# A change to a kernel

A Trainium2 kernel in raw Bass. Each change is traced through the code before it is run; then its result is given, and at the end why.

## The inputs

The reference program's inputs, by name, type and shape:

~~~text
x: float32 [3125, 256]
src: int32 [103125]
dst: int32 [103125]
edge_type_500: int32 [103125]
L0_gnn_mask_embed: float32 [256]
L0_gnn_Wl: float32 [3, 256, 256]
L0_gnn_Wr: float32 [3, 256, 256]
L0_gnn_b: float32 [3, 256]
L0_gnn_gamma: float32 [3, 256]
L0_gnn_beta: float32 [3, 256]
L0_gnn_rmean: float32 [3, 256]
L0_gnn_rvar: float32 [3, 256]
L0_ffn_gate_w: float32 [256, 16]
L0_ffn_gate_b: float32 [16]
L0_ffn_w1: float32 [16, 256, 512]
L0_ffn_b1: float32 [16, 512]
L0_ffn_w2: float32 [16, 512, 256]
L0_ffn_b2: float32 [16, 256]
L0_ffn_gamma: float32 [256]
L0_ffn_beta: float32 [256]
L1_gnn_relation_emb: float32 [500, 256]
L1_gnn_msg_w: float32 [4, 64, 64]
L1_gnn_msg_b: float32 [4, 64]
L1_gnn_upd_w: float32 [4, 64, 64]
L1_gnn_upd_b: float32 [4, 64]
L1_gnn_gate_w: float32 [1, 256]
L1_gnn_gate_b: float32 [1]
L1_ffn_Wr: float32 [256, 8]
L1_ffn_br: float32 [8]
L1_ffn_ln_g: float32 [8, 256]
L1_ffn_ln_b: float32 [8, 256]
L1_ffn_W1: float32 [8, 256, 1024]
L1_ffn_b1: float32 [8, 1024]
L1_ffn_W2: float32 [8, 1024, 256]
L1_ffn_b2: float32 [8, 256]
~~~

## The kernel

This version passes the check below. Parts that the changes do not touch are left out, as marked.

~~~python
from contextlib import ExitStack, contextmanager
import numpy as np
import concourse.bass as bass
from concourse import mybir
ALU = mybir.AluOpType
ACT = mybir.ActivationFunctionType
AX = mybir.AxisListType
F32 = mybir.dt.float32
BF16 = mybir.dt.bfloat16
I32 = mybir.dt.int32
I16 = mybir.dt.int16
F8 = mybir.dt.float8e4
U32 = mybir.dt.uint32
P = 128
N, E, D = 3125, 103125, 256
NT = -(-N // P)
TAIL = N - (NT - 1) * P
NP = NT * P
KD = D // P
J = 5
NJ = NT // J
EPS = 1e-5
EDGE_TILES = -(-E // (4 * P)) * 4
EDGE_ROWS = EDGE_TILES * P + 1024
# ... lines 25 to 28 left out
G = 2
GE = G * P
GROUPS = groups_for(NT, GE)
SW = 16
STRIPS = -(-N // SW)
SPANS = 8
DEEP = 5
LARGEST = DEEP * P
CODES = NT * SW
BATCH_S, BATCHES_S = 7, 28
WIDE = 512
assert BATCH_S * BATCHES_S == STRIPS and CODES <= 512 and GROUPS <= WIDE and STRIPS <= 256
BLOCK = 2 * P
BLOCKS = EDGE_TILES * P // BLOCK
EDGES_AT = NT - 1
PARTS, PER_PART = 101, 4
EVEN = PARTS // 16 * 16
SLOTS, BANKS, LAG, HOT = 12, 6, 2, 6
HALVES, PER_HALF = 2 * BLOCKS, 2 * PER_PART
# ... lines 48 to 53 left out
RT = -(-RELATIONS // P)
# ... lines 55 to 65 left out
        self.engine, self.sem, self.base, self.n = engine, sem, 0, 0
# ... lines 67 to 90 left out
    def sb(self, name, shape, dt=F32):
        return self.ctx.enter_context(self.nc.sbuf_tensor(name, shape, dt))
    def ps(self, name, shape, dt=F32):
        return self.ctx.enter_context(self.nc.psum_tensor(name, shape, dt))
    def sem(self, name):
        self.sems.append(self.ctx.enter_context(self.nc.semaphore(name)))
        return self.sems[-1]
# ... lines 98 to 103 left out
        self.room, self.size, self.at = room, size, 0
    def sb(self, name, shape, dt=F32):
        count = int(np.prod(shape[1:]))
        words = count if dt in (F32, I32) else -(-count // 2)
        assert self.at + words <= self.size, (name, self.at, words)
        ap = self.room[0:shape[0], self.at:self.at + words]
        self.at += words
        if dt != F32:
            ap = ap.bitcast(dt)
        ap = ap[:, 0:count]
        if len(shape) == 3:
            ap = ap.rearrange("p (a b) -> p a b", a=shape[1])
        elif len(shape) == 4:
            ap = ap.rearrange("p (a b d) -> p a b d", a=shape[1], b=shape[2])
        return ap
# ... lines 119 to 123 left out
    c.before = c.sb("before", [P, P])
# ... lines 125 to 154 left out
def prepare_edges(nc, c, I, edges, records, r_table, relation_rows, room):
    bits = SW.bit_length() - 1
# ... lines 157 to 160 left out
    with Core(nc) as k:
# ... lines 162 to 164 left out
        rel, raw, prod = k.sb("rel", [P, RT, W1]), k.sb("rel_raw", [P, RT, D]), k.sb("rel_prod", [P, RT, D])
        gw, gb, gate = k.sb("rel_gw", [P, D]), k.sb("rel_gb", [P, 1]), k.sb("rel_gate", [P, RT])
# ... lines 167 to 188 left out
        before = k.ps("edges_before", [P, 512])
        total = k.ps("edges_total", [P, 512])
        s_edges, s_link, s_rec, s_stored, s_falls, s_fell, s_flag, s_iota, s_count, s_prefix, s_pos, s_order, s_gate = (
# ... lines 192 to 194 left out
        s_clear, s_rel_in, s_gates, s_sigmoid, s_rel, s_wide, s_none, s_alive, s_x = (k.sem(f"prep_{x}") for x in (
            "clear", "rel_in", "gates", "sigmoid", "rel", "wide", "none", "alive", "x"))
        with nc.Block() as block:
            @block.sync
            def _(sp):
# ... lines 200 to 210 left out
                sp.dma_start(relation_rows[last_row:EDGE_ROWS, :].rearrange("(p k) c -> p k c", p=P), none_rows[:, :, :]).then_inc(s_stored, 16)
# ... lines 212 to 215 left out
                sp.wait_ge(s_rel, 1)
                sp.dma_start(r_table.rearrange("(t p) d -> p t d", p=P), rel[:, :, :]).then_inc(s_stored, 16)
                sp.wait_ge(s_stored, 80)
            @block.scalar
            def _(act):
                act.wait_ge(s_gates, 1)
                nc.scalar.activation(gate[:, :], gate[:, :], ACT.Sigmoid).then_inc(s_sigmoid, 1)
# ... lines 223 to 226 left out
            def _(pe):
# ... lines 228 to 231 left out
                nc.tensor.matmul(total[:, 0:STRIPS], c.ones[:, :], counts[:, 0:STRIPS], start=True, stop=True).then_inc(s_prefix, 1)
            @block.vector
            def _(dve):
# ... lines 235 to 249 left out
                v.tensor_scalar(gate[:, :], gate[:, :], gb[:, 0:1], None, ALU.add).then_inc(s_gates, 1)
# ... lines 251 to 319 left out
                v.tensor_tensor(rel[:, :, 0:D], raw[:, :, :], bc(gate[:, :].unsqueeze(2), [P, RT, D]), ALU.mult)
                v.tensor_copy(rel[:, :, D], gate[:, :]).then_inc(s_rel, 1)
            @block.gpsimd
            def _(pool):
# ... lines 324 to 330 left out
                unsorted = pool.value_load(c.flags[0:1, 0:1], min_val=0, max_val=1)
                pool.dma_start(edges[last_row:EDGE_ROWS, :].rearrange("(p k) c -> p (k c)", p=P),
                               given[last_row:EDGE_ROWS, :].rearrange("(p k) c -> p (k c)", p=P)).then_inc(s_copy, 16)
                with pool.If(unsorted):
                    pool.wait_ge(s_pos, 1)
                    with pool.Fori(0, EDGE_TILES // SCAT) as i:
                        pool.tensor_copy(slot_pos[:, :], pos_i[:, bass.ds(i * SCAT, SCAT)]).then_inc(s_gate, 1)
                        pool.tensor_copy(slot_edge[:, :, :], ed[:, bass.ds(i * SCAT, SCAT), :]).then_inc(s_gate, 1)
                        pool.wait_ge(s_gate, i * 4 + 2)
                        pool.sem_inc(s_gate, 1)
# ... lines 341 to 344 left out
                        pool.sem_inc(s_gate, 1)
# ... lines 346 to 352 left out
def edge_blocks(nc, c, loads, relation):
    bits = P.bit_length() - 1
    with Core(nc) as k:
# ... lines 356 to 358 left out
        at = k.sb("eb_at", [1, 3, EDGES_AT], I32)
# ... lines 360 to 368 left out
        src_out = k.sb("eb_src", [P, HALVES + EDGES_AT], I32)
        near_out = k.sb("eb_near", [P, HALVES + EDGES_AT])
# ... lines 371 to 374 left out
        s_lists, s_link, s_row, s_near, s_turn, s_spread, s_out, s_saved, s_more, s_pick = (k.sem(f"eb_{x}") for x in (
            "lists", "link", "row", "near", "turn", "spread", "out", "saved", "more", "pick"))
        work = RelationRows(nc, c, k, "re", *relation)
        with nc.Block() as block:
# ... lines 379 to 382 left out
            def _(act):
                work.store(act, 0, work.pairs)
                work.stored(act)
            @block.sync
            def _(sp):
                rows_of = c.lists.rearrange("a (n b e) -> a n b e", n=PARTS, b=PER_HALF)
                for parts in (slice(0, EVEN), slice(EVEN, PARTS)):
                    for a in range(2):
                        sp.dma_start(both[parts, a, :, :], rows_of[a, parts, :, :]).then_inc(s_lists, 16)
                sp.wait_ge(s_lists, 64)
# ... lines 393 to 399 stand in the diff
                sp.dma_start(c.tab["b_src_d"], src_out[:, :]).then_inc(s_saved, 16)
                sp.dma_start(c.tab["b_near_d"], near_out[:, :]).then_inc(s_saved, 16)
                sp.wait_ge(s_tables, 1)
                for name in ("g_base", "g_start", "g_tile"):
                    sp.dma_start(c.tab[name + "_d"], c.tab[name][:, :]).then_inc(s_saved, 16)
                sp.wait_ge(s_saved, 16 * 7)
                sp.wait_ge(s_more, 16 * len(loads))
            @block.vector
# ... lines 408 to 414 stand in the diff
                st.link(v.tensor_copy(row_of[:, 1, :], at[:, 2, :]))
                v.tensor_scalar(row_of[:, 1, :], row_of[:, 1, :], 0.0, float(1 << 21), ALU.is_equal, ALU.mult).then_inc(s_row, 1)
                dve.wait_ge(s_lists, 64)
                st.link(v.tensor_copy(first_i[:, 0, :], both[:, 1, :, 0]))
                st.link(v.tensor_scalar(first_i[:, 1, :], first_i[:, 0, :], bits, None, ALU.arith_shift_right))
                st.link(v.tensor_scalar_min(first_i[:, 1, :], first_i[:, 1, :], NT))
                st.link(v.tensor_copy(base[:, :], first_i[:, 1, :]))
                st.link(v.tensor_scalar_mul(base[:, :], base[:, :], float(P)))
                v.tensor_tensor(near[:, :, :], bc(base[:, :].unsqueeze(2), [PARTS, PER_HALF, P]), both[:, 1, :, :], ALU.subtract).then_inc(s_near, 1)
                dve.wait_ge(s_spread, 1)
# ... lines 425 to 432 left out
                for q in range(4):
                    out = src_out if q < 2 else near_out
                    view = out[:, 0:HALVES].rearrange("p (n b) -> p b n", b=PER_HALF)[:, (q % 2) * PER_PART:(q % 2 + 1) * PER_PART, :]
                    v.tensor_copy(view, turned[:, q, 0:BLOCKS].rearrange("p (b n) -> p b n", b=PER_PART))
                dve.wait_ge(s_turn, 2)
                v.tensor_copy(src_out[:, HALVES:], extra[:, 0:EDGES_AT])
                v.tensor_tensor(near_out[:, HALVES:], shift[:, :], extra[:, 32:32 + EDGES_AT], ALU.subtract).then_inc(s_out, 1)
# ... lines 440 to 445 left out
                st.link(v.tensor_scalar(col_i[:, 1:2], col_i[:, 0:1], size_bits, size_bits, ALU.arith_shift_right, ALU.logical_shift_left))
# ... lines 447 to 454 left out
                v.tensor_scalar_mul(c.tab["g_base"][:, :], cls[:, 0:GROUPS], float(P))
                v.tensor_scalar_mul(c.tab["g_tile"][:, 1:1 + GROUPS], cls[0:1, 0:GROUPS], 1.0)
                v.memset(c.tab["g_tile"][:, 0:1], NT)
                st.link(v.scalar_tensor_tensor(start_f[:, :], c.wide_iota[0:1, 0:GROUPS], float(GE), pos[0:1, 0:GROUPS], ALU.mult, ALU.add))
                v.tensor_scalar_min(c.tab["g_start"][:, :], start_f[:, :], float(EDGE_TILES * P)).then_inc(s_tables, 1)
            @block.tensor
            def _(pe):
# ... lines 462 to 467 left out
                for q in range(4):
                    for b in range(PER_PART):
                        half = (q % 2) * PER_PART + b
                        src = both[:, 0, half, :] if q < 2 else near[:, half, :]
# ... lines 472 to 486 left out
def group_table(v, st, per, per_i, n, size):
    st.link(v.tensor_scalar_add(per[:, 1, 0:n], per[:, 0, 0:n], float(size - 1)))
    st.link(v.tensor_copy(per_i[:, 0, 0:n], per[:, 1, 0:n]))
    bits = size.bit_length() - 1
    st.link(v.tensor_scalar(per_i[:, 1, 0:n], per_i[:, 0, 0:n], bits, bits, ALU.arith_shift_right, ALU.logical_shift_left))
    st.link(v.tensor_copy(per[:, 1, 0:n], per_i[:, 1, 0:n]))
    st.link(v.tensor_tensor(per[:, 4, 0:n], per[:, 0, 0:n], per[:, 1, 0:n], ALU.subtract))
    st.link(v.tensor_scalar_mul(per[:, 1, 0:n], per[:, 1, 0:n], 1.0 / size))
    st.link(v.memset(per[:, 2, 0:n], 0.0))
    st.link(v.tensor_tensor_scan(per[:, 3, 0:n], per[:, 1, 0:n], per[:, 2, 0:n], 0.0, ALU.add, ALU.add))
    st.link(v.tensor_tensor(per[:, 5, 0:n], per[:, 3, 0:n], per[:, 1, 0:n], ALU.subtract))
    st.link(v.tensor_scalar_mul(per[:, 5, 0:n], per[:, 5, 0:n], float(size)))
# ... lines 499 to 504 stand in the diff
        gap = k.sb(f"{name}_gap", [P, HOT, 2, P])
        onehot = k.sb(f"{name}_onehot", [P, HOT, 2, P])
# ... lines 507 to 514 stand in the diff
                for kernel in kernels:
                    kernel.load(act)
                def places(n):
                    g = n
                    act.wait_ge(s_sum, g + (SLOTS + 2 - HOT))
                    for t in range(2):
                        last = nc.scalar.activation(gap[:, n % HOT, t, :], c.iota[:, 0:P], ACT.Abs, bias=c.tab["b_near"][:, bass.ds(g * 2 + t, 1)])
# ... lines 522 to 532 stand in the diff
            def _(sp):
                for n in range(BLOCKS):
# ... lines 535 to 546 stand in the diff
                    pool.wait_ge(s_sum, (n + 2))
                    pool.sem_inc(s_gate, 1)
# ... lines 549 to 562 stand in the diff
                        return half - HALVES + 1
                    return nc.s_assert_within(dve.value_load(c.tab["b_tile"][0:1, at:at + 1]), 0, NT,
                                              skip_runtime_bounds_check_because="b_tile holds node numbers over 128, clipped to NT")
                def add(n):
                    tiles = [tile_of(2 * (n - LAG) + t) for t in range(2)]
                    dve.wait_ge(s_sum, n + (SLOTS + 2 - LAG))
                    for t in range(2):
                        dve.wait_ge(s_acc, 2 * n + t + BANKS)
                        here = acc[:, bass.ds(tiles[t], 1), 0:used].rearrange("p a d -> p (a d)")
                        v.tensor_tensor(here, here, sums[:, (2 * (n - LAG) + t) % BANKS, 0:used], ALU.add).then_inc(s_acc, 1)
                v.memset(c.tab["b_tile"][:, 0:2 * LAG], NT).then_inc(s_acc, 1)
# ... lines 574 to 583 stand in the diff
                    add(n)
            @block.tensor
            def _(pe):
# ... lines 587 to 602 stand in the diff
    with Core(nc) as k:
        gate, gate_bias = k.sb(f"{name}_gate", [P, KD, ne]), k.sb(f"{name}_gate_bias", [P, ne])
        stats = k.sb(f"{name}_stats", [P, 2, J, 6])
        mean, gap, var, root, rstd, down = (k.sb(f"{name}_{x}", [P, 2, J]) for x in ("mean", "gap", "var", "root", "rstd", "down"))
        xT = k.sb(f"{name}_xT", [P, 2, KD, P])
        x_turns, scores = k.ps(f"{name}_x_turns", [P, 2, 512]), k.ps(f"{name}_scores", [P, 512])
        s_gate, s_link, s_var, s_root, s_down, s_xn, s_xt, s_xT, s_score, s_table = (k.sem(f"{name}_{x}") for x in (
            "gate_in", "link", "var", "root", "down", "xn", "xt", "xT", "score", "table"))
        if update:
            acc, weight, offset = update
            aT, tmp = k.sb(f"{name}_aT", [P, 2, KD, P]), k.sb(f"{name}_tmp", [P, J, D])
            a_turns, product = k.ps(f"{name}_a_turns", [P, 2, 512]), k.ps(f"{name}_product", [P, PRODUCTS, 512])
            s_at, s_aT, s_product, s_used = (k.sem(f"{name}_{x}") for x in ("at", "aT", "product", "used"))
        s_tables = k.sem(f"{name}_tables_in")
        with nc.Block() as block:
            @block.sync
            def _(sp):
                sp.dma_start(gate[:, :, :], gate_w.rearrange("(k p) n -> p k n", p=P), allow_slow_non_contiguous=True).then_inc(s_gate, 16)
                sp.dma_start(gate_bias[:, :], row(gate_b)).then_inc(s_gate, 16)
                for out, src in tables:
                    sp.dma_start(out, src).then_inc(s_tables, 16)
                for i in range(NJ):
                    sp.wait_ge(s_xn, (i + 1) * J)
                    sp.dma_start(xn_table[i * J * P:(i + 1) * J * P, :].rearrange("(t p) d -> p t d", p=P), c.xn[:, i * J:(i + 1) * J, :])\
# ... lines 627 to 631 left out
            def _(pe):
                def turn(t):
                    if t >= 2:
                        pe.wait_ge(s_aT, t - 1)
                    for hf in range(KD):
                        last = nc.tensor.transpose(a_turns[:, t % 2, hf * P:(hf + 1) * P], acc[:, t, hf * P:(hf + 1) * P], c.ident[:, :])
# ... lines 638 to 645 left out
                def turn_rows(t):
# ... lines 647 to 649 left out
                    for hf in range(KD):
                        last = nc.tensor.transpose(x_turns[:, t % 2, hf * P:(hf + 1) * P], c.xn[:, t, hf * P:(hf + 1) * P], c.ident[:, :])
                    last.then_inc(s_xt, 1)
                def score(t):
                    pe.wait_ge(s_xT, t + 1)
                    for hf in range(KD):
                        last = nc.tensor.matmul(scores[:, t * ne:(t + 1) * ne], xT[:, t % 2, hf, :], gate[:, hf, :], start=hf == 0, stop=hf == KD - 1)
                    last.then_inc(s_score, 1)
                pe.wait_ge(s_gate, 32)
# ... lines 659 to 670 left out
            def _(act):
                for n in range(NT + LATE + 1):
                    if update and n < NT:
# ... lines 674 to 676 left out
                        nc.scalar.activation(aT[:, n % 2, :, :].rearrange("p k c -> p (k c)"), a_turns[:, n % 2, 0:D], ACT.Copy).then_inc(s_aT, 1)
                    t = n - LATE - 1
                    if 0 <= t < NT:
# ... lines 680 to 682 left out
                        nc.scalar.activation(xT[:, t % 2, :, :].rearrange("p k c -> p (k c)"), x_turns[:, t % 2, 0:D], ACT.Copy).then_inc(s_xT, 1)
                    i, at = divmod(n - (2 * J - 2), J)
# ... lines 685 to 695 left out
            def _(dve):
# ... lines 697 to 705 left out
                for i in range(NJ):
# ... lines 707 to 724 left out
                    v.scalar_tensor_tensor(var[:, q, :], gap[:, q, :], 0.25, var[:, q, :], ALU.mult, ALU.add).then_inc(s_var, 1)
# ... lines 726 to 743 left out
        at = NT * D
# ... lines 745 to 756 left out
def gnn0_start(nc, c, I, x_dram, room, g, z, folded, relations):
    with Core(nc) as k:
# ... lines 759 to 765 left out
        s_link, s_var, s_root, s_bn, s_bnroot, s_w, s_norm, s_turn, s_hT, s_z, s_hi, s_rest, s_q1, s_q2, s_z0, s_saved = (
# ... lines 767 to 769 left out
        with nc.Block() as block:
# ... lines 771 to 814 left out
            def _(act):
# ... lines 816 to 819 left out
                def parts_of(t):
                    act.wait_ge(s_z, t + 1)
                    nc.scalar.activation(g[:, t, 2 * D:3 * D], dense0[:, t % 2, 0:D], ACT.Copy).then_inc(s_hi, 1)
                    act.wait_ge(s_rest, t + 1)
                    nc.scalar.activation(g[:, t, 0:D], rest[:, :], ACT.Copy).then_inc(s_q1, 1)
                for t in range(NT):
# ... lines 826 to 828 left out
                    nc.scalar.activation(hT[:, t % 2, :, :].rearrange("p k c -> p (k c)"), turns[:, t % 2, 0:D], ACT.Copy).then_inc(s_hT, 1)
# ... lines 830 to 853 left out
            def _(sp):
                work.store(sp, 0, 8)
                sp.wait_ge(s_norm, NT)
                sp.dma_start(z[:, D:2 * D].rearrange("(t p) d -> p t d", p=P), h[:, :, :]).then_inc(s_saved, 16)
                sp.wait_ge(s_w, 4)
                for l in (1, 2):
                    sp.dma_start(folded[l - 1, :, 0:4 * D], f.w[:, l, :, :].rearrange("p k n -> p (k n)")).then_inc(s_saved, 16)
                    sp.dma_start(folded[l - 1, :, 4 * D:5 * D], f.shift[:, l, :]).then_inc(s_saved, 16)
                for b in range(NJ):
                    work.store(sp, 8 + 2 * b, 10 + 2 * b)
                    sp.wait_ge(s_z0, (b + 1) * J)
                    sp.dma_start(z[b * J * P:(b + 1) * J * P, 0:D].rearrange("(t p) d -> p t d", p=P), f.z[:, b * J:(b + 1) * J, :])\
                        .then_inc(s_saved, 16)
                sp.wait_ge(s_saved, 16 * (5 + NJ))
# ... lines 868 to 872 left out
def matrix_and_layers(nc, c, records, m, ga, gb, x1, zh, folded, x_dram, relation):
# ... lines 874 to 876 left out
    with Core(nc) as k:
        Q, R, OWN, BANKS = 4, BATCH_S, DEEP - 2, 3
        rec = k.sb("b_rec", [P, Q, R, DEEP, 4])
        code = k.sb("b_code", [P, Q, 2, R, DEEP])
        at = k.sb("b_at", [P, 2, DEEP, P], BF16)
        gap = k.sb("b_gap", [P, 2, DEEP - OWN, P], BF16)
# ... lines 883 to 908 left out
        acc = k.ps("ly_acc", [P, 2, 512])
        turns, dense = k.ps("ly_turns", [P, 2, D]), k.ps("ly_dense", [P, 2, 512])
        s_rec = [k.sem(f"b_rec{q}") for q in range(Q)]
        s_code, s_gap, s_oh, s_at, s_strip, s_m = (k.sem(f"b_{x}") for x in ("code", "gap", "onehot", "at", "strip", "m"))
        (s_fold, s_sum, s_new, s_turn, s_hT, s_z, s_hi, s_rest, s_q1, s_q2, s_z0, s_link, s_over, s_flag, s_count, s_minus) = (
            k.sem(f"ly_{x}") for x in ("fold", "sum", "new", "turn", "hT", "z", "hi", "rest", "q1", "q2", "z0", "link",
# ... lines 915 to 920 left out
        with nc.Block() as block:
            @block.sync
            def _(sp):
                def records_in(b):
                    starts = [sp.value_load(c.tab["a_start"][0:1, b * R + n:b * R + n + 1], min_val=0, max_val=EDGE_TILES * P) for n in range(R)]
                    if b >= Q:
                        sp.wait_ge(s_oh, (b - Q + 1) * R)
# ... lines 928 to 931 left out
                def tile_in(n):
                    l, d = divmod(n, NT)
                    rows = slice(d * P, (d + 1) * P)
# ... lines 935 to 939 left out
                    if l < 2:
                        sp.dma_start(zin[:, n % 2, :], zh[l][rows, :]).then_inc(s_zin[n % 2], 16)
                    else:
                        sp.dma_start(zin[:, n % 2, 0:D], zh[l][rows, 0:D]).then_inc(s_zin[n % 2], 16)
# ... lines 944 to 978 left out
            def _(pe):
                def strip(n):
                    if n >= BANKS:
                        pe.wait_ge(s_m, n - BANKS + 1)
                    pe.wait_ge(s_at, n + 1)
                    pe.wait_ge(s_oh, n + 1)
# ... lines 985 to 1017 left out
                for n in range(steps):
# ... lines 1019 to 1027 left out
                    if q == PER - 1:
                        last.then_inc(s_sum, 1)
# ... lines 1030 to 1033 left out
                for n in range(NT, 3 * NT):
                    free(n)
                    if n - 1 < 2 * NT:
# ... lines 1037 to 1040 left out
                        add(n, range(DENSE, NT)).then_inc(s_sum, 1)
                    else:
                        add(n, range(NT)).then_inc(s_sum, 1)
# ... lines 1044 to 1046 left out
            def _(act):
                def places(n):
# ... lines 1049 to 1053 left out
                    last.then_inc(s_gap, 1)
                    if n >= 2:
                        act.wait_ge(s_strip, n - 1)
                    act.wait_ge(s_gap, n + 1)
                    nc.scalar.activation(at[:, n % 2, OWN:DEEP, :], gap[:, n % 2, :, :], ACT.Relu, bias=1.0, scale=-1.0).then_inc(s_at, 1)
                def keep(n):
                    act.wait_ge(s_strip, n + 1)
                    nc.scalar.activation(m[:, :, n * SW:(n + 1) * SW],
                                         strips[:, n % BANKS, 0:CODES].rearrange("p (t w) -> p t w", w=SW), ACT.Copy, saturate=False).then_inc(s_m, 1)
                def turned(n):
# ... lines 1064 to 1066 left out
                    nc.scalar.activation(hT[:, n % 2, :, :].rearrange("p k c -> p (k c)"), turns[:, n % 2, :], ACT.Copy).then_inc(s_hT, 1)
                def high(n):
                    act.wait_ge(s_z, n + 1)
                    nc.scalar.activation(g[1 - n // NT][:, n % NT, 2 * D:3 * D], dense[:, n % 2, 0:D], ACT.Copy).then_inc(s_hi, 1)
                def middle(n):
                    act.wait_ge(s_rest, n + 1)
                    nc.scalar.activation(g[1 - n // NT][:, n % NT, 0:D], rest[:, :], ACT.Copy).then_inc(s_q1, 1)
# ... lines 1074 to 1083 left out
                for n in range(NT - 1, 2 * NT):
# ... lines 1085 to 1088 left out
                    if d >= 0:
                        nc.scalar.activation(junk[:, :], m[:, d, :], ACT.Copy, accum_out=c.deg[:, 0, d:d + 1], saturate=False).then_inc(s_count, 1)
# ... lines 1091 to 1095 left out
            def _(dve):
                v, st = nc.vector, Steps(dve, s_link)
                def onehots(n):
# ... lines 1099 to 1114 left out
                    last.then_inc(s_oh, 1)
                def finish(n):
                    l, d = divmod(n, NT)
                    z, own, a, r = zin[:, n % 2, 0:D], zin[:, n % 2, D:2 * D], acc[:, n % 2, :], c.rdeg[:, d:d + 1]
                    dve.wait_ge(s_sum, n + 1)
# ... lines 1120 to 1180 left out
class RelationRows:
    def __init__(self, nc, c, k, name, r_table, out, first, tiles, alone=False, ring=4):
# ... lines 1183 to 1189 left out
        self.s_gate = k.sem(f"{name}_gate")
    def fetch(self, pool, first, upto):
        for q in range(first, upto):
# ... lines 1193 to 1195 left out
            pool.sem_inc(self.s_gate, 1)
# ... lines 1197 to 1205 left out
    def both(self, pool, q):
        self.fetch(pool, q, q + 1)
        if q >= 2:
            pool.sem_inc(self.s_gate, 1)
# ... lines 1210 to 1235 left out
def crowded_gnn0(nc, c, I, edges, h_tables, x1, zh0):
    with Core(nc) as k:
        h, x = k.sb("w_h", [P, NT, D]), k.sb("w_x", [P, NT, D])
        acc = k.sb("w_acc", [P, NT + 1, D + 1])
# ... lines 1240 to 1243 left out
        onehot, rows = k.sb("w_onehot", [P, G, P]), k.sb("w_rows", [P, G, D + 1])
# ... lines 1245 to 1249 left out
        sums, turns, result, counted = (k.ps(f"w_{x}", [P, 512]) for x in ("sums", "turns", "result", "counted"))
# ... lines 1251 to 1254 left out
        s_rows = c.pool_sem("w_rows")
        by_tile = "(t p) d -> p t d"
        with nc.Block() as block:
            @block.sync
            def _(sp):
                crowded = sp.value_load(c.flags[0:1, 1:2], min_val=0, max_val=1)
                with sp.If(crowded):
                    sp.dma_start(h_tables[0][0:NP, :], zh0[0:NP, D:2 * D]).then_inc(s_start, 16)
                    for name in ("g_base", "g_start", "g_tile"):
                        sp.dma_start(c.tab[name][:, :], c.tab[name + "_d"]).then_inc(s_start, 16)
# ... lines 1265 to 1268 left out
                    for layer in range(3):
# ... lines 1270 to 1283 left out
                        sp.dma_start(table[0:NP, :].rearrange(by_tile, p=P), h[:, :, :]).then_inc(s_saved, 16)
                        sp.wait_ge(s_saved, 16 * (layer + 1))
                        sp.sem_inc(s_table, 1)
                    sp.dma_start(c.x[:, :, :], x1[0:NP, :].rearrange(by_tile, p=P)).then_inc(s_saved, 16)
                    sp.wait_ge(s_saved, 64)
            @block.gpsimd
            def _(pool):
                crowded = pool.value_load(c.flags[0:1, 1:2], min_val=0, max_val=1)
                with pool.If(crowded):
                    pool.wait_ge(s_start, 112)
                    for layer in range(3):
                        if layer:
                            pool.wait_ge(s_table, layer)
                        with pool.Fori(0, GROUPS) as g:
                            pool.wait_ge(s_ed, g * 16 + layer * GROUPS * 16 + 16)
                            pool.sem_inc(s_one, 1)
                            for t in range(G):
                                pool.indirect_dma_start(rows[:, t, 0:D], None, h_tables[min(layer, 1)],
                                                        bass.IndirectOffsetOnAxis(ap=ed[:, t, 0:1], axis=0)).then_inc(s_rows, 16)
            @block.vector
            def _(dve):
                v, st = nc.vector, Steps(dve, s_link)
                crowded = dve.value_load(c.flags[0:1, 1:2], min_val=0, max_val=1)
                with dve.If(crowded):
# ... lines 1308 to 1312 left out
                    with dve.Fori(0, EDGE_TILES) as e:
                        dve.wait_ge(s_used, e + 1)
                        v.tensor_scalar(low[:, :], c.iota[:, 0:P], part[:, 0, bass.ds(e, 1)], None, ALU.is_equal)
                        v.tensor_scalar(tile_of[:, :], c.iota[:, 0:NT], part[:, 1, bass.ds(e, 1)], None, ALU.is_equal).then_inc(s_cnt, 1)
# ... lines 1317 to 1319 left out
                    for layer in range(3):
                        st.link(v.memset(acc[:, :, :], 0.0))
                        with dve.Fori(0, GROUPS) as g, st.each(g, GROUPS, 2):
# ... lines 1323 to 1330 left out
                            here = acc[:, bass.ds(tile, 1), :].rearrange("p a d -> p (a d)")
# ... lines 1332 to 1361 left out
            def _(pe):
                crowded = pe.value_load(c.flags[0:1, 1:2], min_val=0, max_val=1)
                with pe.If(crowded):
# ... lines 1365 to 1369 left out
                    for layer in range(3):
                        with pe.Fori(0, GROUPS) as g:
# ... lines 1372 to 1375 left out
                            last.then_inc(s_sum, 1)
# ... lines 1377 to 1396 left out
def experts(nc, c, I, name, ne, nf, tiles, softmax_first, w1, b1, w2, b2, logits, xn_table, norm, act_fn, combine_rows, relation=None, out=None):
    ys = c.dram(f"{name}_ys", [NP + P if out is not None else tiles * P, D])
    with Core(nc) as k:
        weight = k.sb(f"{name}_weight", [P, 2, NT])
        slot = k.sb(f"{name}_slot", [P, 2, NT], I32)
# ... lines 1402 to 1404 left out
def feed_forward(nc, c, name, ne, nf, tiles, softmax_first, logits, w1, b1, w2, b2, norm, act_fn, relation, weight, slot, xn_table, ys, out):
    FC, Q, Y = nf // P, 4, 4 if out is not None else 2
# ... lines 1407 to 1410 left out
    with Core(nc) as k:
# ... lines 1412 to 1443 left out
        rank, total, named_at = pY[0], pY[1], pX[0]
# ... lines 1445 to 1469 left out
        with nc.Block() as block:
# ... lines 1471 to 1479 left out
            def _(sp):
                def first(t, s):
# ... lines 1482 to 1484 left out
                    half = KD * nf // 2
# ... lines 1486 to 1492 left out
                def stored(i, s):
                    sp.wait_ge(s_yb, 2 * i + s + 1)
                    sp.dma_start(ys[bass.ds((i - 1) * (2 * P) + s * P, P), :], yb[:, s, :]).then_inc(s_st[s], 16)
# ... lines 1496 to 1526 left out
                else:
                    for s in range(Y):
                        sp.wait_ge(s_added[s], 16 * (tiles // Y))
                    for n in range(J):
                        rows = slice(n * N // J, (n + 1) * N // J)
                        sp.dma_start(out[rows, :], ys[rows, :]).then_inc(s_copied, 16)
                    sp.wait_ge(s_copied, 16 * J)
            @block.tensor
            def _(pe):
# ... lines 1536 to 1569 left out
                nc.tensor.matmul(total[:, 0:NT * ne], c.ones[:, :], flat, start=True, stop=True).then_inc(s_rank, 1)
# ... lines 1571 to 1597 left out
            def _(act):
# ... lines 1599 to 1601 left out
                for q in range(2):
                    act.wait_ge(s_tiles, q + 1)
                    nc.scalar.activation(named[:, q, :, 1, :], tile_hit[:, q, :, :], ACT.Copy, scale=c.lane[:, 0:1]).then_inc(s_named, 1)
# ... lines 1605 to 1609 left out
                with act.Fori(0, tiles // 2) as i:
                    for s in range(2):
# ... lines 1612 to 1622 left out
                        for f in range(FC):
                            if f % BF == 0:
                                act.wait_ge(s_h, t * HB + f // BF + 1 + 2 * HB)
                            nc.scalar.activation(hT[:, s, f, :], pH[s][:, f * P:(f + 1) * P], act_fn,
                                                 bias=b1s[:, bass.ds(e, 1), f]).then_inc(s_hT, 1)
# ... lines 1628 to 1781 left out
class RowNorm:
    def __init__(self, nc, k, name):
        self.nc = nc
        self.stats, self.mean, self.gap, self.var, self.root, self.rstd = (k.sb(f"{name}_{x}", [P, J] + more) for x, more in (
            ("stats", [6]), ("mean", []), ("gap", []), ("var", []), ("root", []), ("rstd", [])))
# ... lines 1787 to 1790 left out
    def rows(self, dve, v, st, src, dst, n):
# ... lines 1792 to 1800 left out
        v.scalar_tensor_tensor(self.var[:, :], self.gap[:, :], 0.25, self.var[:, :], ALU.mult, ALU.add).then_inc(self.s_var, 1)
# ... lines 1802 to 1806 left out
def gather_results(nc, c, name, k, ys, slot):
# ... lines 1808 to 1810 left out
    def work(pool):
        pool.memset(k.got[:, :, NT - 1, :], 0.0).then_inc(k.s_rest, 1)
        for i in range(NJ):
            if i == NJ - 1:
                pool.wait_ge(k.s_rest, 1)
            for t in range(i * J, i * J + J):
                n = P if t < NT - 1 else TAIL
                for q in range(2):
                    pool.indirect_dma_start(k.got[0:n, q, t, :], None, ys,
                                            bass.IndirectOffsetOnAxis(ap=slot[0:n, q, t:t + 1], axis=0)).then_inc(k.s_got[i], 16)
    return work
def combine_and_norm(nc, c, name, I, ys, weight, slot, xn, h_table):
    with Core(nc) as k:
# ... lines 1824 to 1828 left out
        mean, gap, var, root, rstd, down, rstd_src, down_src = (k.sb(f"{name}_{x}", [P, 2, J]) for x in (
# ... lines 1830 to 1833 left out
        s_saved = [k.sem(f"{name}_saved{q}") for q in range(2)]
        y = k.got[:, 0, :, :]
        with nc.Block() as block:
# ... lines 1837 to 1840 left out
            def _(sp):
                sp.dma_start(g[:, :], row(I["L0_ffn_gamma"])).then_inc(s_gb, 16)
                sp.dma_start(b[:, :], row(I["L0_ffn_beta"])).then_inc(s_gb, 16)
                for i in range(NJ):
                    sp.wait_ge(s_last, i + 1)
                    sp.wait_ge(s_row, (i + 1) * J)
                    sp.dma_start(h_table[i * J * P:(i + 1) * J * P, :].rearrange("(t p) d -> p t d", p=P), out[:, i % 2, :, :])\
                        .then_inc(s_saved[i % 2], 16)
                for q in range(2):
                    sp.wait_ge(s_saved[q], 16 * ((NJ + 1 - q) // 2))
            @block.scalar
            def _(act):
# ... lines 1853 to 1863 left out
                def next_rows(i):
                    act.wait_ge(s_down2, i + 1)
                    if i >= 2:
                        act.wait_ge(s_saved[i % 2], 16 * (i // 2))
# ... lines 1868 to 1886 left out
            def _(dve):
# ... lines 1888 to 1900 left out
                def sum_up(i):
                    dve.wait_ge(k.s_got[i], 16 * 2 * J)
                    for q in range(2):
                        for j in range(J):
                            t = i * J + j
                            to = xn[:, t, :] if q == 0 else y[:, t, :]
                            last = v.scalar_tensor_tensor(y[:, t, :], k.got[:, q, t, :], weight[:, q, t:t + 1], to, ALU.mult, ALU.add)
                        st.link(last)
                    moments(y, 0, i).then_inc(s_var1, 1)
# ... lines 1910 to 1921 left out
                def scale_next(i):
# ... lines 1923 to 1930 left out
                    if i >= 2:
                        dve.wait_ge(s_saved[i % 2], 16 * (i // 2))
# ... lines 1933 to 1979 left out
class Beside:
# ... lines 1981 to 1991 left out
        t, at = divmod(n - self.FIRST - late, self.EVERY)
# ... lines 1993 to 2030 left out
    def scalar(self, act, n):
        nc = self.nc
        if n == self.TABLES + 4:
            act.wait_ge(self.s_turn, 1)
            nc.scalar.activation(self.wT[:, :, :].rearrange("p m d -> p (m d)"), self.turns[:, :], ACT.Copy).then_inc(self.s_turned, 1)
        if n == self.TABLES + 12:
            act.wait_ge(self.s_turn, 2)
            nc.scalar.activation(self.hT[:, :, :].rearrange("p m c -> p (m c)"), self.turns[:, 0:D], ACT.Copy).then_inc(self.s_turned, 1)
        if (t := self.tile(n, 4)) is not None:
            act.wait_ge(self.s_turn, t + 3)
            act.wait_ge(self.s_result, t + 2)
            nc.scalar.activation(self.hT[:, :, :].rearrange("p m c -> p (m c)"), self.turns[:, 0:D], ACT.Copy).then_inc(self.s_turned, 1)
# ... lines 2043 to 2055 left out
def gnn1(nc, c, I, relation_rows, h_table, logits, xn_table):
    with Core(nc) as k:
        acc = k.sb("acc1", [P, NT + 1, D + 1])
        weight, offset = k.sb("g1_weight", [P, KD, D]), k.sb("g1_offset", [P, D])
        with Core(nc) as kk:
# ... lines 2061 to 2064 left out
            beside = Beside(nc, c, kk, wm, bm, wu, bu, weight, offset)
            aggregate(nc, c, "agg_r", h_table, W1, acc, relation_rows, kernels, beside)
        norm_and_gate(nc, c, "ng1", E1, I["L1_ffn_Wr"], I["L1_ffn_br"], logits, xn_table, (acc, weight, offset))
def build(nc, I, out):
    with Core(nc) as c:
# ... lines 2070 to 2075 left out
        relation_rows = c.dram("relation_rows", [EDGE_ROWS, W1])
# ... lines 2077 to 2083 left out
        c.tab = {}
        c.lists = c.dram("edge_lists", [2, EDGE_TILES * P])
        block_tables = {"b_src": ([P, HALVES + EDGES_AT], I32), "b_near": ([P, HALVES + EDGES_AT], F32),
                        "b_tile": ([1, HALVES], I32), "b_start": ([1, EDGES_AT], I32)}
        for name, (shape, dt) in block_tables.items():
            c.tab[name + "_d"] = c.dram(name + "_d", shape, dt)
        for name, (shape, dt) in tables.items():
            c.tab[name + "_d"] = c.dram(name + "_d", shape, dt)
        shared = c.sb("parts1_and_x", [P, NT * GW // 2])
        c.x = shared[:, 0:NT * D].rearrange("p (t d) -> p t d", d=D)
        gb = shared[:, :].bitcast(BF16).rearrange("p (t w) -> p t w", t=NT)
        x1, h_tables, zh0 = gnn0(nc, c, I, edges, r_table, relation_rows, gb, tables)
        free = NT * D
        for name in ("g_base", "g_start", "g_tile", "b_src", "b_near", "b_start"):
            (parts, size), dt = {**tables, **block_tables}[name]
            c.tab[name] = shared[0:parts, free:free + size].bitcast(dt)
# ... lines 2100 to 2106 stand in the diff
                      [(c.tab[n][:, :], c.tab[n + "_d"]) for n in ("b_src", "b_near", "b_start")]
                      + [(c.tab["b_tile"][:, 2 * LAG:HALVES + 2 * LAG], c.tab["b_tile_d"])])
        c.h = c.sb("h1", [P, NT, D])
        h1_table = c.dram("h1_table", [NP, W1])
        def finish0(ys, weight, slot, xn):
            combine_and_norm(nc, c, "f0", I, ys, weight, slot, xn, h1_table)
        experts(nc, c, I, "f0", E0, F0, TILES0, False, I["L0_ffn_w1"], I["L0_ffn_b1"], I["L0_ffn_w2"], I["L0_ffn_b2"],
                logits[0], xn_table, None, ACT.Relu, finish0,
                (r_table, relation_rows, sum(SHARES[:3]), SHARES[3]))
        gnn1(nc, c, I, relation_rows, h1_table, logits[1], xn_table)
        experts(nc, c, I, "f1", E1, F1, TILES1, True, I["L1_ffn_W1"], I["L1_ffn_b1"], I["L1_ffn_W2"], I["L1_ffn_b2"],
# ... lines 2118 to 2150 left out
~~~

## The check

Each version is built for the chip and then run in the instruction-level simulator with its race detector on. The run must end, and the outputs must be finite and agree with the reference within bounds. A version can fail by a data race, a semaphore race, a deadlock, NaN or inf, wrong values, a read of memory that it has not written, or a refusal by the build. The simulator fills memory that was never written with NaN and refuses most reads of bytes that still belong to an earlier tile.

## Change 1, to the kernel above

~~~diff
--- before.py
+++ after.py
@@ -393,7 +393,7 @@
                 for out, src in loads:
                     sp.dma_start(out, src, allow_slow_non_contiguous=True).then_inc(s_more, 16)
                 sp.wait_ge(s_row, 1)
-                sp.dma_start(c.tab["b_start_d"], at[:, 0, :]).then_inc(s_saved, 16)
+                sp.dma_start(c.tab["b_start_d"], at[:, 1, :]).then_inc(s_saved, 16)
                 sp.wait_ge(s_near, 1)
                 sp.dma_start(c.tab["b_tile_d"].rearrange("a (n b) -> (a n) b", n=PARTS), first_i[:, 1, :]).then_inc(s_saved, 16)
                 sp.wait_ge(s_out, 1)
@@ -408,7 +408,6 @@
             def _(dve):
                 v, st = nc.vector, Steps(dve, s_link)
                 starts = c.tab["a_start"][0:1, P // SW:P // SW * EDGES_AT + 1:P // SW]
-                v.tensor_scalar(at[:, 0, :], starts, bits, bits, ALU.arith_shift_right, ALU.logical_shift_left)
                 v.tensor_scalar(at[:, 1, :], starts, bits, None, ALU.arith_shift_right)
                 st.link(v.tensor_scalar(at[:, 2, :], starts, P - 1, None, ALU.bitwise_and))
                 v.tensor_copy(row_of[:, 0, :], at[:, 1, :])
@@ -499,6 +498,8 @@
 def aggregate(nc, c, name, table, width, acc, relation_rows, kernels, beside):
     used = D + 1
     total = BLOCKS + EDGES_AT // 2
+    saved = c.saved[:, :].rearrange("p (t d) -> p t d", d=used)
+    behind = HOT - 1
     with Core(nc) as k:
         rows = k.sb(f"{name}_rows", [P, SLOTS, 2, width])
         rel = k.sb(f"{name}_rel", [P, SLOTS, 2, width])
@@ -507,8 +508,8 @@
         sums = k.ps(f"{name}_sums", [P, BANKS, 512])
         s_rel = [k.sem(f"{name}_rel{s}") for s in range(SLOTS)]
         s_rows = [c.pool_sem(f"{name}_rows{s}") for s in range(SLOTS)]
-        s_gap, s_oh, s_ready, s_sum, s_acc, s_gate = (k.sem(f"{name}_{x}") for x in (
-            "gap", "onehot", "ready", "sum", "acc", "gate"))
+        s_gap, s_oh, s_ready, s_save, s_sum, s_acc, s_gate = (k.sem(f"{name}_{x}") for x in (
+            "gap", "onehot", "ready", "save", "sum", "acc", "gate"))
         with nc.Block() as block:
             @block.scalar
             def _(act):
@@ -522,11 +523,19 @@
                     last.then_inc(s_gap, 1)
                     act.wait_ge(s_gap, g + 1)
                     nc.scalar.activation(onehot[:, n % HOT, :, :], gap[:, n % HOT, :, :], ACT.Relu, bias=1.0, scale=-1.0).then_inc(s_oh, 1)
+                def save(n):
+                    tiles = [act.value_load(c.tab["b_tile"][0:1, 2 * (n + LAG) + t:2 * (n + LAG) + t + 1], min_val=0, max_val=NT) for t in range(2)]
+                    act.wait_ge(s_ready, n + 1)
+                    for t in range(2):
+                        last = nc.scalar.activation(saved[:, bass.ds(tiles[t], 1), :].rearrange("p a d -> p (a d)"), rows[:, n % SLOTS, t, 0:used], ACT.Copy)
+                    last.then_inc(s_save, 1)
                 for n in range(total):
                     if n == SLOTS:
                         for kernel in kernels:
                             kernel.order_blades(act)
                         beside.ordered(act)
+                    if 0 <= n - behind < BLOCKS:
+                        save(n - behind)
                     places(n)
                     beside.scalar(act, n)
             @block.sync
@@ -535,12 +544,6 @@
                     sp.wait_ge(s_sum, n + 2)
                     src = relation_rows[n * BLOCK:(n + 1) * BLOCK, :].rearrange("(k p) c -> p k c", p=P)
                     sp.dma_start(rel[:, n % SLOTS, :, :], src).then_inc(s_rel[n % SLOTS], 16)
-                for n in range(BLOCKS, total):
-                    starts = [sp.value_load(c.tab["b_start"][0:1, at:at + 1], min_val=0, max_val=EDGE_TILES * P)
-                              for at in (2 * (n - BLOCKS), 2 * (n - BLOCKS) + 1)]
-                    sp.wait_ge(s_sum, n + 2)
-                    for t in range(2):
-                        sp.dma_start(rel[:, n % SLOTS, t, :], relation_rows[bass.ds(starts[t], P), :]).then_inc(s_rel[n % SLOTS], 16)
             @block.gpsimd
             def _(pool):
                 def gather(n, indices):
@@ -549,14 +552,11 @@
                     for t in range(2):
                         pool.indirect_dma_start(rows[:, n % SLOTS, t, :], None, table,
                                                 bass.IndirectOffsetOnAxis(ap=indices[:, t:t + 1], axis=0)).then_inc(s_rows[n % SLOTS], 16)
-                for n in range(total):
+                for n in range(BLOCKS):
                     gather(n, c.tab["b_src"][:, n * 2:n * 2 + 2])
             @block.vector
             def _(dve):
                 v = nc.vector
-                def loads_of(n):
-                    slot = [q for q in range(n + 1) if q % SLOTS == n % SLOTS]
-                    return sum(16 if q < BLOCKS else 32 for q in slot)
                 def tile_of(half):
                     at = half + 2 * LAG
                     if half >= HALVES:
@@ -574,10 +574,11 @@
                 v.memset(acc[:, :, :], 0.0).then_inc(s_acc, BANKS - 1)
                 dve.wait_ge(s_acc, BANKS)
                 for n in range(total):
-                    dve.wait_ge(s_rel[n % SLOTS], loads_of(n))
-                    dve.wait_ge(s_rows[n % SLOTS], (n // SLOTS + 1) * 32)
-                    here = rows[:, n % SLOTS, :, 0:used]
-                    v.tensor_tensor(here, here, rel[:, n % SLOTS, :, 0:used], ALU.mult).then_inc(s_ready, 1)
+                    if n < BLOCKS:
+                        dve.wait_ge(s_rel[n % SLOTS], (n // SLOTS + 1) * 16)
+                        dve.wait_ge(s_rows[n % SLOTS], (n // SLOTS + 1) * 32)
+                        here = rows[:, n % SLOTS, :, 0:used]
+                        v.tensor_tensor(here, here, rel[:, n % SLOTS, :, 0:used], ALU.mult).then_inc(s_ready, 1)
                     add(n)
                     beside.vector(dve, v, n)
                 for n in range(total, total + LAG):
@@ -587,16 +588,21 @@
                 for q in range(2 * LAG):
                     last = nc.tensor.matmul(sums[:, BANKS - 1 - q, 0:used], c.zero_b[:, 0:P], c.zero_b[:, 0:used], start=True, stop=True)
                 last.then_inc(s_sum, SLOTS + 1)
-                def sum_up(g, n):
-                    pe.wait_ge(s_acc, 2 * (g + LAG + 1))
-                    pe.wait_ge(s_oh, g + 1)
-                    pe.wait_ge(s_ready, g + 1)
+                def again(n, t):
+                    at = 2 * (n - BLOCKS) + t
+                    half = pe.value_load(c.tab["b_start"][0:1, at:at + 1], min_val=0, max_val=HALVES - 1)
+                    tile = pe.value_load(c.tab["b_tile"][0:1, bass.ds(half + 2 * LAG, 1)], min_val=0, max_val=NT)
+                    return saved[:, bass.ds(tile, 1), :].rearrange("p a d -> p (a d)")
+                def sum_up(n):
+                    terms = [rows[:, n % SLOTS, t, 0:used] if n < BLOCKS else again(n, t) for t in range(2)]
+                    pe.wait_ge(s_acc, 2 * (n + LAG + 1))
+                    pe.wait_ge(s_oh, n + 1)
+                    pe.wait_ge(s_save, min(n + 1, BLOCKS))
                     for t in range(2):
-                        last = nc.tensor.matmul(sums[:, (2 * n + t) % BANKS, 0:used], onehot[:, n % HOT, t, :], rows[:, n % SLOTS, t, 0:used],
-                                                start=True, stop=True)
+                        last = nc.tensor.matmul(sums[:, (2 * n + t) % BANKS, 0:used], onehot[:, n % HOT, t, :], terms[t], start=True, stop=True)
                     last.then_inc(s_sum, 1)
                 for n in range(total):
-                    sum_up(n, n)
+                    sum_up(n)
                     beside.tensor(pe, n)
 def norm_and_gate(nc, c, name, ne, gate_w, gate_b, logits, xn_table, update=None, tables=()):
     PRODUCTS, LATE = 3, 2 * J
@@ -2100,7 +2106,8 @@
             free += size
         c.tab["b_tile"] = c.sb("b_tile", [1, HALVES + 2 * LAG], I32)
         crowded_gnn0(nc, c, I, edges, h_tables, x1, zh0)
-        c.xn = c.sb("xn", [P, NT, D])
+        c.saved = c.sb("xn", [P, (NT + 1) * (D + 1)])
+        c.xn = c.saved[:, 0:NT * D].rearrange("p (t d) -> p t d", d=D)
         logits = [c.sb(f"logits{q}", [P, NT, ne]) for q, ne in enumerate((E0, E1))]
         xn_table = c.dram("xn_table", [NP, D])
         norm_and_gate(nc, c, "ng0", E0, I["L0_ffn_gate_w"], I["L0_ffn_gate_b"], logits[0], xn_table, None,
~~~

### Trace

1. Inventory, in diff order.
   - `b_start_d` now comes from `at[:, 1, :]` (start >> 7) instead of the rounded start; the write of `at[:, 0, :]` goes.
   - `aggregate` gains `saved`, a [P, 26, 257] view of `c.saved`, `behind = HOT - 1`, and the semaphore `s_save`.
   - ACT gains `save(n)`, called as `save(n - behind)` ahead of `places(n)`.
   - SP loses the reloads for blocks 404 to 415, and Pool loses their gathers.
   - DVE loses `loads_of`, and multiplies only for n < BLOCKS.
   - PE gains `again`, takes its terms from `rows` or `saved`, and waits on `s_save` in place of `s_ready`.
   - `c.saved` is 26*257 = 6682 words; `c.xn` is its first 6400.

2. Constants. NT = 25, D = 256, EDGE_TILES = ceil(103125/512)*4 = 808, BLOCKS = 404, HALVES = 808, EDGES_AT = 24, total = 416. SLOTS = 12, BANKS = 6, LAG = 2, HOT = 6, so `behind` = 5.

3. `b_start` meaning. Starts are at most 103125, and 103125 >> 7 = 805, within `max_val=HALVES - 1` = 807. `at[:, 1, :]` is written before the linked write of `at[:, 2, :]`; SP waits `s_row` 1, which a later DVE instruction raises. The DMA is ordered behind the data. Nothing printed reads `at[:, 0, :]` any more.

4. Does `saved[tile]` hold the right half? `b_tile` gives the tile of a half's first edge. Sorted edges make it monotone, so the last half with tile T is the one that crosses out of T. A boundary inside half h uses saved[b_tile[h]], and the next half already has a larger tile. Where a start is an exact multiple of 128, h may not be the last half of its tile, but `row_of[:, 1, :]` becomes 1 << 21 for remainder 0, which feeds the mask. The saved value is finite there, because h itself wrote that tile. Values agree.

5. Indices. ACT reads `b_tile` at 2*(n+2)+t: 4 for the first, 811 for the last, with width 812. PE reads half + 4, at most 811. DVE's memset covers only 0 to 3, so it touches neither. Tile NT = 25 fits the 26 places.

6. Slot reuse and read order. PE block n waits `s_save` n+1; ACT raised that after waiting `s_ready` n+1. The product is therefore complete before both reads of `rows`. The `s_sum` increment of PE block n follows the save, so a refill guarded by `s_sum` cannot overtake the ACT read. For n >= 404 the wait is for 404, all saves. Both writes of one `save` may hit the same tile, but ScalarE is strict FIFO, so the second stays last.

7. DVE and loads. A slot's `s_rel` now receives 16 per block, and the wait is `(n // SLOTS + 1) * 16`: n = 0 gives 16, n = 12 gives 32, n = 403 gives 34*16. The gathers are two DMAs, 32 per block. Both agree with the issuing loops.

8. Operands and space. An ACT copy SBUF to SBUF is legal, and PE reads `saved` from SBUF in fp32 like `rows`. Growth is 282 words, 1128 bytes per partition; the total cannot be formed. `c.xn` is written again by `norm_and_gate` after `aggregate`, and nothing printed in `aggregate` or `Beside` reads it.

9. Does the delay of five trips close a cycle through `places`? `s_sum` begins at 13. `places(n)` waits n+8, so PE must have finished n-5 blocks, the last being n-6. PE block n-6 needs save(n-6), done in ACT trip n-1. At n = 6, block 0 needs save(0), done in trip 5. This loop closes with one trip to spare.

10. Through DVE? `add(n)` waits n+12, so PE block n-2 must be done. Its save falls in ACT trip n+3, which comes after `places(n+2)`, needing block n-4. Save(n) needs multiply n, after add(n-1), needing block n-3, needing save(n-3) in ACT trip n+2, earlier than trip n+5. PE block n needs add(n-1) for its banks. No cycle here. At the end, save(403) is in ACT trip 408, under 416.

11. The remaining ACT work in each trip is `beside.scalar(act, n)`. Its waits are on PE: `if n == self.TABLES + 4: act.wait_ge(self.s_turn, 1)`, then `tile(n, 4)` with `s_turn` t+3. What trip of PE raises `s_turn`? `beside.tensor(pe, n)` runs after `sum_up(n)`, and PE executes in program order. So a turn placed in PE trip m is behind `pe.wait_ge(s_save, m + 1)`, hence behind save(m), which ACT issues at the head of trip m+5.

12. Numbers relative to `TABLES`. If the first turn is in PE trip TABLES, PE stands at `s_save` >= TABLES+1. ACT in trip TABLES+4 has done saves up to TABLES-1, so `s_save` = TABLES. ACT then waits `s_turn` >= 1 in that same trip, before save(TABLES) in trip TABLES+5. PE waits for ACT and ACT for PE. A turn at TABLES+1 to TABLES+4 is stuck likewise.

13. Did the old code permit this distance? PE block m needed `s_oh` m+1, raised in ACT trip m, and `s_ready` from DVE. An ACT wait in trip m+4 for PE trip m was then harmless. The new dependency moves PE's allowed progress from ACT trip m to m+5, and the four-trip spacing in `Beside` is one short.

14. The same holds for tiles. `self.tile(n, 4)` uses `divmod(n - self.FIRST - late, self.EVERY)`. A PE turn with `late` 0 is in trip n-4, which needs save(n-4) in ACT trip n+1. Only a turn at least five trips earlier would escape. The body of `Beside.tensor` is left out, so its exact trip is not confirmed; the name and the `late` argument point to an offset from 0 to 4.

15. Weighing. Indices, counts, the saved values and slot reuse close. The open place is the ACT wait on `s_turn` four trips behind, against a save five trips behind that PE now needs. With a turn at any nonnegative offset it locks on every schedule, and no data race precedes it. The forecast is a deadlock in `aggregate` near trip TABLES+4, with the omitted tensor placement as the remaining doubt.

Verdict before the run: it deadlocks (chance of passing: 21 in 100).

### Result

The version failed with a data race.

~~~text
RaceCondition: Single-core race (core 0)
WRITE(xn) without proper synchronization with prior op WRITE(xn) which is Activation instruction #1649, but this WRITE is only synchronized with Activation instructions through #1647.
Prior Instruction I-26016 : ACT Activation out=[dt.float32@xn_set:R[Activation_tmp_26014][[6682, 128], [1, 257]]] in=[dt.float32@agg_r_rows_set:[[6240, 128], [1, 257]], 0, 1, 0] func=ActivationFunctionType.Copy 
Current Instruction I-26023 : ACT Activation out=[dt.float32@xn_set:R[Activation_tmp_26021][[6682, 128], [1, 257]]] in=[dt.float32@agg_r_rows_set+260:[[6240, 128], [1, 257]], 0, 1, 0] func=ActivationFunctionType.Copy  update:S[agg_r_save]++1
~~~

## Trying a fix

The message names two ACT copies into `xn`: instruction #1649 from `agg_r_rows`, then one from `+260`, the t = 1 half, carrying `agg_r_save`. They are the two writes of one `save`. When both halves have one tile, `tiles[0] == tiles[1]` and the destinations coincide. The added loop over `t` puts no wait between them, so synchronization reaches only #1647. Step 6 took queue order for completion. Separate saves are divided by the `s_gap` wait in `places`. A repair must complete the first copy before the second; counting each copy on `s_save` supplies that, and PE then counts two per block. Steps 11 to 14 also give a likely deadlock in `Beside`: PE block n needs ACT trip n+5. Saving in trip n removes that extra distance.

~~~diff
--- before.py
+++ after.py
@@ -500,5 +500,5 @@
     total = BLOCKS + EDGES_AT // 2
     saved = c.saved[:, :].rearrange("p (t d) -> p t d", d=used)
-    behind = HOT - 1
+    behind = 0
     with Core(nc) as k:
         rows = k.sb(f"{name}_rows", [P, SLOTS, 2, width])
@@ -528,6 +528,7 @@
                     act.wait_ge(s_ready, n + 1)
                     for t in range(2):
-                        last = nc.scalar.activation(saved[:, bass.ds(tiles[t], 1), :].rearrange("p a d -> p (a d)"), rows[:, n % SLOTS, t, 0:used], ACT.Copy)
-                    last.then_inc(s_save, 1)
+                        if t:
+                            act.wait_ge(s_save, 2 * n + 1)
+                        nc.scalar.activation(saved[:, bass.ds(tiles[t], 1), :].rearrange("p a d -> p (a d)"), rows[:, n % SLOTS, t, 0:used], ACT.Copy).then_inc(s_save, 1)
                 for n in range(total):
                     if n == SLOTS:
@@ -598,5 +599,5 @@
                     pe.wait_ge(s_acc, 2 * (n + LAG + 1))
                     pe.wait_ge(s_oh, n + 1)
-                    pe.wait_ge(s_save, min(n + 1, BLOCKS))
+                    pe.wait_ge(s_save, 2 * min(n + 1, BLOCKS))
                     for t in range(2):
                         last = nc.tensor.matmul(sums[:, (2 * n + t) % BANKS, 0:used], onehot[:, n % HOT, t, :], terms[t], start=True, stop=True)
~~~

Before its second copy, ACT waits for 2n+1, exactly the first copy's count; PE waits for 2(n+1), at most 808. The `s_gap` wait still separates successive saves. With `behind` 0, PE block n needs no later ACT trip than its `s_oh` wait already required. The new risk is that ACT trip n now follows multiply n, which would lock if a left-out DVE step waited for a later ACT trip. Space is unchanged, so passing is likely. Chance of passing: 77 in 100.

The patched version passed the check.

The pass confirms that a wait between the two copies clears the race, and that the new counts and order complete; the patched version was not run on a chip. The patch cures the fault by real order and keeps the change. The `behind = 0` hunk rests on a guess at the left-out lines of `Beside`. No run tested it alone, so the deadlock is not proven. The hunk gives up ACT's five-trip slack behind the multiply.

## Why change 1 failed

The deciding rule is the race detector's, as the message states it: a later ACT write to bytes that an earlier ACT write also covers must stand behind a wait or an explicit drain that covers the earlier write. Before the change, the tile-addressed writes in `aggregate` were those of `add`, each behind its own `s_acc` wait. The Trainium skill's PSUM page calls ScalarE queues strict FIFO; its VectorE page measures stale same-engine reads after writes. The race was reported in the simulator, so the run does not show what a chip would leave in `saved`.

The trace in hindsight. Step 6 met the right pair and dismissed it: "Both writes of one `save` may hit the same tile, but ScalarE is strict FIFO, so the second stays last." The same ACT function showed the discipline needed: `places` increments `s_gap` and then executes `act.wait_ge(s_gap, g + 1)` before the dependent activation, although both run on ACT.

Step 15's "no data race precedes it" is therefore false. The run ended at the race and did not show the deadlock of steps 11 to 14. Their arithmetic holds if a turn sits in PE trip TABLES: `s_save` is TABLES in ACT trip TABLES+4, and PE needs TABLES+1. In the patched version `save(n)` stands in ACT trip n, so the save of block TABLES comes before that `s_turn` wait and this cycle is absent. Whether the race repair alone would have hung was not run.

To carry over. When a change adds writes on ScalarE or VectorE that can meet the same bytes, as at register-held offsets that can be equal, look before the later write for a wait that covers the earlier one. Strict FIFO issue does not satisfy the race detector there. The accumulating matmuls of `score` write the same bytes on TensorE with no wait between them, in a version that passes.
